# A change to a kernel

A Trainium2 kernel in raw Bass for eight cores. Each change is traced through the code before it is run; then its result is given, and at the end why.

## The inputs

From the reference program:

~~~python
kernel_name = 'mk_dlrm_tower_d1_rec_r8_3e640b'
~~~

The reference program's inputs, by name, type and shape, before any split over the cores:

~~~text
dense_ctx: float32 [2048, 16]
ids: int32 [2048, 32]
tbl_0: float32 [1250, 64]
tbl_1: float32 [1250, 64]
tbl_2: float32 [1000, 64]
tbl_3: float32 [12500, 64]
tbl_4: float32 [125000, 64]
tbl_5: float32 [1250, 64]
tbl_6: float32 [1000, 64]
tbl_7: float32 [1250, 64]
tbl_8: float32 [1250, 64]
tbl_9: float32 [125000, 64]
tbl_10: float32 [1000, 64]
tbl_11: float32 [12500, 64]
tbl_12: float32 [1000, 64]
tbl_13: float32 [1000, 64]
tbl_14: float32 [125000, 64]
tbl_15: float32 [1000, 64]
tbl_16: float32 [1000, 64]
tbl_17: float32 [12500, 64]
tbl_18: float32 [1250, 64]
tbl_19: float32 [1000, 64]
tbl_20: float32 [12500, 64]
tbl_21: float32 [1000, 64]
tbl_22: float32 [1250, 64]
tbl_23: float32 [1000, 64]
tbl_24: float32 [1000, 64]
tbl_25: float32 [1000, 64]
tbl_26: float32 [1250, 64]
tbl_27: float32 [1250, 64]
tbl_28: float32 [12500, 64]
tbl_29: float32 [12500, 64]
tbl_30: float32 [1000, 64]
tbl_31: float32 [1000, 64]
W_top1: float32 [512, 512]
b_top1: float32 [512]
W_top2: float32 [512, 256]
b_top2: float32 [256]
W_top3: float32 [256, 1]
L0_rec_kernel: float32 [64, 496, 64]
~~~

## The kernel

This version passes the check below. Lines that stand in the diff are not repeated here, as marked.

~~~python
from contextlib import ExitStack
import numpy as np
# ... lines 3 to 9 stand in the diff
ACT = mybir.ActivationFunctionType
CORES = 8
BATCH, FIELDS, DIM, DENSE = 2048, 32, 64, 16
H1, H2 = 512, 256
N = BATCH // CORES
# ... lines 15 to 34 stand in the diff
LOOKUP_PARTITIONS = LOOKUP_ROWS // LOOKUP_CHUNKS
ORDER = [f for f in range(FIELDS) if all(f not in pair for pair in LOOKUP_FIELDS.values())]
for phase, pair in LOOKUP_FIELDS.items():
    ORDER[2 * phase:2 * phase] = pair
# ... lines 39 to 130 stand in the diff
            return ctx.enter_context(nc.sbuf_tensor(name, shape, dt))
        def psum(name, shape):
# ... lines 133 to 165 stand in the diff
        e_ps = psum("e_ps", [128, 2, N])
        h1_ps = psum("h1_ps", [128, 2, N])
        ident_loaded = sem("ident_loaded")
        sel_loaded = sem("sel_loaded")
        idx_loaded = sem("idx_loaded")
# ... lines 171 to 191 stand in the diff
        pool_multiplied = sem("pool_multiplied")
        items_summed = sem("items_summed")
        z_stored = sem("z_stored")
        h1_formed = sem("h1_formed")
        h1_stored = sem("h1_stored")
        h2_formed = sem("h2_formed")
        h2_stored = sem("h2_stored")
# ... lines 199 to 206 stand in the diff
            return prod[:, i // 2 % (PROD_SLOTS // 2), :, i % 2, :]
# ... lines 208 to 322 stand in the diff
                pe.wait_ge(lookups_loaded[n], 2 * 16)
                for j in range(LOOKUP_CHUNKS):
                    pe.wait_ge(one_hot_ready, n * LOOKUP_CHUNKS + j + 1)
                    for field, here in enumerate(HALVES):
                        last = nc.tensor.matmul(e_out(p)[here], looked_in[:, n, field, j],
                                                one_hot[:, n, j, field],
# ... lines 329 to 389 stand in the diff
            def h1_step(n, b, starts):
                return nc.tensor.matmul(h1_out(n), w1_sb[:, b, n * 128:(n + 1) * 128], z_sb[:, b, :],
                                        start=starts and b == 0 and n % 2 == 0,
                                        stop=b == Z_BLOCKS - 1 and n % 2 == 1)
# ... lines 394 to 412 stand in the diff
                    for n in range(H1_BLOCKS):
                        last = h1_step(n, b, False)
# ... lines 415 to 538 stand in the diff
                     ).then_inc(h1_stored, 1)
            for j in range(H2_BLOCKS):
                act.wait_ge(h2_formed, j + 1)
                relu(h2_sb[:, j, :], t_ps[:, 0, 2 * j, :], b2_sb[:, j:j + 1]).then_inc(h2_stored, 1)
            act.wait_ge(y_formed, 1)
            nc.scalar.copy(y_sb[:], t_ps[0:1, 1, 0, :]).then_inc(y_stored, 1)
            act.wait_ge(y_stored, 1)
            act.dma_start(y_out, y_sb[:]).then_inc(y_written, 16)
            act.wait_ge(y_written, 16)
def kernel(**inputs):
    from concourse.bass_utils import run_bass_kernel_spmd
    nc = bass.Bass("TRN2", target_bir_lowering=False)
    repeated, per_core = {}, {}
    def declare(name, shape, dtype):
        return nc.dram_tensor(name, shape, mybir.dt.from_np(dtype), kind="ExternalInput").ap()
    def give(name, array):
        repeated[name] = np.ascontiguousarray(array)
        return declare(name, array.shape, array.dtype)
    def give_split(name, array):
        per_core[name] = np.ascontiguousarray(array)
        return declare(name, array.shape[1:], array.dtype)
    ordered = np.asarray(inputs["ids"])[:, ORDER]
    ids = ordered.reshape(CORES, SUBS, 128, FIELDS)
    ids = give_split("ids_in", ids.transpose(0, 2, 3, 1).reshape(CORES, 128, FIELDS * SUBS))
    wanted = ordered[:, [2 * p + field for p in LOOKUP_PHASES for field in range(2)]]
# ... lines 564 to 594 stand in the diff
~~~

## The check

Each version is built for the chip and then run in the instruction-level simulator with its race detector on. The run must end, and the outputs must be finite and agree with the reference within bounds. A version can fail by a data race, a semaphore race, a deadlock, NaN or inf, wrong values, a read of memory that it has not written, or a refusal by the build. The simulator fills memory that was never written with NaN and refuses most reads of bytes that still belong to an earlier tile. The race detector takes semaphore waits and drains, with what follows from them, as order. Queue order serves between TensorE's matmuls and transposes, except in the row-tile case below; on another engine it does not order a compute instruction's write after an earlier compute instruction's read, whatever the distance. It also counts as data races, when nothing orders them, two engines on one PSUM bank and 32-partition quadrant, reads included; two matmuls from different row tiles of one tiling mode into one bank and quadrant; and two Pool instructions in which different Q7 cores both read or both write the same 16 partitions, the cores being counted from each operand's start partition. A wait on an engine's compute instruction covers its earlier compute instructions. Most reads of SBUF or PSUM bytes last written under another tensor's name are refused, padding included.

## Change 1, to the kernel above

~~~diff
--- before.py
+++ after.py
@@ -3,7 +3,6 @@
 import concourse.bass as bass
 from concourse import mybir
 F32 = mybir.dt.float32
-F32R = mybir.dt.float32r
 I32 = mybir.dt.int32
 U32 = mybir.dt.uint32
 ALU = mybir.AluOpType
@@ -15,20 +14,11 @@
 SUBS = N // 128
 PAIRS = FIELDS * (FIELDS - 1) // 2
 PHASES = FIELDS // 2
-Z_ROWS_ALL = PAIRS + DENSE
-Z_BLOCKS = Z_ROWS_ALL // 128
+Z_BLOCKS = (PAIRS + DENSE) // 128
+Z_BANKS = Z_BLOCKS // 2
 H1_BLOCKS, H2_BLOCKS = H1 // 128, H2 // 128
-PIECE = 1024
-LOAD = 2 * PIECE
-K_COLS = PAIRS * DIM
-K_LOADS = -(-K_COLS // LOAD)
-LAST_WIDTH = (K_COLS - (K_LOADS - 1) * LOAD) // 2
-STAGE_SLOTS = 8
-MOVING_SLOTS = 4
 T_SLOTS = 2
 PROD_SLOTS = 8
-RAW_SLOTS, LO_SLOTS = 4, 3
-K_SLOTS = 8
 LOOKUP_FIELDS = {0: (2, 6), 2: (10, 12)}
 LOOKUP_PHASES = list(LOOKUP_FIELDS)
 LOOKUP_ROWS, LOOKUP_CHUNKS = 1000, 8
@@ -39,92 +29,66 @@
 def pair_row(r, c):
     r, c = sorted((ORDER[r], ORDER[c]))
     return r * (FIELDS - 1) - r * (r - 1) // 2 + c - r - 1
+def units_in_order():
+    units = []
+    for m in range(1, PHASES):
+        left = list(range(m))
+        if len(units) % 2:
+            units.append((m, left.pop(min(1, m - 1))))
+        if len(left) % 2:
+            left = left[1:] + left[:1] if left[0] == 0 else left
+        units += [(m, k) for k in left]
+    return units
+UNITS = units_in_order()
+TAILS = PHASES // 2
+K_COLS = len(UNITS) * 2 * DIM
+def unit_col(m, k):
+    return (m * (m - 1) // 2 + k) * 2 * DIM
+def tail_col(t):
+    return K_COLS + t * DIM
 def plan():
-    k_order, at = [], {}
-    for m in range(PHASES):
-        if m % 2:
-            for n in (m - 1, m):
-                at[(2 * n, 2 * n + 1)] = len(k_order) * DIM
-                k_order.append((2 * n, 2 * n + 1))
-        for k in ([m - 1] if m % 2 else []) + list(range(m - m % 2)):
-            for c in (2 * m, 2 * m + 1):
-                for r in (2 * k, 2 * k + 1):
-                    at[(r, c)] = len(k_order) * DIM
-                    k_order.append((r, c))
-    items = []
-    for m in range(PHASES):
-        if m % 2:
-            chunks = [(at[(2 * m - 2, c)], 2 * DIM, c) for c in (2 * m, 2 * m + 1)]
-            chunks += [(at[(2 * n, 2 * n + 1)], DIM, 2 * n + 1) for n in (m - 1, m)]
-            items.append({"m": m, "k": m - 1, "tail": m // 2, "chunks": chunks})
-        for k in range(0, m - 1, 2):
-            chunks = [(at[(2 * kk, c)], 2 * DIM, c) for kk in (k, k + 1) for c in (2 * m, 2 * m + 1)]
-            items.append({"m": m, "k": k, "tail": None, "chunks": chunks})
-    z_rows = [None] * Z_ROWS_ALL
-    per_bank = 2 * len(items) // Z_BLOCKS
-    for i, item in enumerate(items):
-        bank, s = divmod(i, per_bank)
-        for q, (_, columns, c) in enumerate(item["chunks"]):
-            row = 128 * (2 * bank + s % 2) + 32 * q + 2 * (s // 2)
-            if columns == DIM:
-                z_rows[row] = pair_row(c - 1, c)
-                z_rows[row + 1] = PAIRS + 2 * item["tail"] + q - 2
+    items = [(b[0], (a, b), None) for a, b in zip(UNITS[::2], UNITS[1::2])]
+    half = max(i for i, item in enumerate(items) if item[0] <= PHASES // 2 - 1) + 1
+    items.insert(half, (PHASES // 2 - 1, None, 0))
+    items.append((PHASES - 1, None, 1))
+    z_rows = [None] * (Z_BLOCKS * 128)
+    for i, (_, units, group) in enumerate(items):
+        bank, place = divmod(i // 2, 16)
+        for q in range(4):
+            row = 128 * (2 * bank + i % 2) + 32 * q + 2 * place
+            if units is None:
+                t = 4 * group + q
+                z_rows[row] = pair_row(4 * t, 4 * t + 1)
+                z_rows[row + 1] = pair_row(4 * t + 2, 4 * t + 3)
             else:
-                k = item["k"] + (q // 2 if item["tail"] is None else 0)
+                m, k = units[q % 2]
+                c = 2 * m + q // 2
                 z_rows[row] = pair_row(2 * k, c)
                 z_rows[row + 1] = pair_row(2 * k + 1, c)
-    assert sorted(z_rows) == list(range(Z_ROWS_ALL))
-    return k_order, items, z_rows
+    for j in range(2):
+        for q in range(4):
+            for e in range(2):
+                z_rows[128 * (2 + j) + 32 * q + 30 + e] = PAIRS + 8 * j + 2 * q + e
+    assert sorted(z_rows) == list(range(PAIRS + DENSE))
+    return items, z_rows
 HALVES = (slice(0, 64), slice(64, 128))
-K_ORDER, ITEM_LIST, Z_ROWS = plan()
+ITEM_LIST, Z_ROWS = plan()
 ITEMS = len(ITEM_LIST)
-Z_BANKS = Z_BLOCKS // 2
-ITEMS_PER_BANK = ITEMS // Z_BANKS
-LAST_ITEM = [max(i for i, x in enumerate(ITEM_LIST) if m in {c // 2 for _, _, c in x["chunks"]})
-             for m in range(PHASES)]
-LOADS_OF = [sorted({col // LOAD for col, _, _ in x["chunks"]}) for x in ITEM_LIST]
-LAST_ITEM_OF_LOAD = [max(i for i in range(ITEMS) if load in LOADS_OF[i]) for load in range(K_LOADS)]
-TENSOR_STEPS = """
-    T1 U2 T2 T3 F0 U4 T4 U4 T5 U2 F1 F2 U4 F3 T6 S0 F4 F5 S2 F6 T7 F7 S4 F8 F9 T8 S6 F10 F11 S8 F12
-    F13 T9 S10 F14 T10 F15 S12 F16 F17 S14 F18 F19 S16 T11 F20 T12 F21 S18 F22 F23 S20 F24 F25 S22
-    F26 F27 T13 T14 S24 F28 F29 S26 F30 F31 S28 F32 F33 S30 F34 F35 T15 S32 F36 F37 S34 F38 F39 S36
-    F40 F41 S38 F42 F43 H F44 F45 S40 F46 F47 S42 F48 F49 S44 F50 F51 S46 F52 F53 S48 F54 F55 S50
-    F56 F57 S52 F58 F59 S54 F60 F61 S56 F62 F63 S58 S60 S62
-"""
-VECTOR_STEPS = """
-    O4 O5 K0 E0 O6 O7 E1 K1 K2 M0 E2 E3 E4 M1 E5 M2 M3 E6 M4 K3 M5 M6 M7 E7 M8 M9 E8 M10 M11 K4 M12
-    K5 M13 M14 E9 M15 E10 M16 M17 K6 M18 M19 M20 M21 E11 M22 M23 K7 M25 E12 M26 M27 E13 M28 M29 M30
-    M31 E14 M33 M34 M35 E15 M36 M37 M38 M39 K11 M41 M42 M43 M44 M46 M47 M48 M49 M50 M51 M53 M54 M55
-    M56 M58 M59 M60 M61 M62 M63
-"""
-SCALAR_STEPS = """
-    K0 K1 E0 E1 L0 K2 L1 E2 E3 E4 L2 L3 E5 E6 K3 E7 K4 E8 K5 E9 E10 K6 E11 E12 K7 P24 K8 E13 K9 E14
-    P32 K10 Z0 E15 K11 P40 K12 P45 K13 K14 P52 K15 P57 Z1
-"""
-SYNC_STEPS = """
-    R2 P0 P1 P2 D4 R3 D5 R4 D6 P3 R5 D7 W D8 P4 P5 R6 D9 D10 P6 R7 D11 R8 P7 D12 R9 D13 P8 R10 P9
-    D14 R11 P10 D15 R12 P11 R13 P12 R14 P13 P14 R15 P15
-"""
-POOL_STEPS = """
-    M24 K8 K9 M32 K10 M40 K12 M45 K13 K14 M52 K15 M57
-"""
-POOL_ITEMS = [24, 32, 40, 45, 52, 57]
-EARLY = 4
-def vector_items(i):
+FIRST_ITEM = [min(i for i, x in enumerate(ITEM_LIST) if x[0] >= m) for m in range(PHASES)]
+POOL_ITEMS = [34, 38, 42, 46, 50, 54]
+H_AT = 48
+def transpose_before(item):
+    return [p for p in range(1, PHASES)
+            if max(0, FIRST_ITEM[p] - (0 if p < 5 else 1 if p < 7 else 3)) == item]
+def by_vector(i):
     return i + 1 - sum(j <= i for j in POOL_ITEMS)
-def wait_multiplied(engine, i, by_vector, by_pool):
+def wait_multiplied(engine, i, vector_sem, pool_sem):
     if i in POOL_ITEMS:
-        engine.wait_ge(by_pool, POOL_ITEMS.index(i) + 1)
+        engine.wait_ge(pool_sem, POOL_ITEMS.index(i) + 1)
     else:
-        engine.wait_ge(by_vector, vector_items(i))
-def uppers(p):
-    return 4 * min(p, EARLY) + 2 * max(0, p - EARLY)
-def placed_with(p):
-    return 2 * sum(x >= EARLY for x in range(p % MOVING_SLOTS, p + 1, MOVING_SLOTS))
-def steps(order):
-    return [(step[0], int(step[1:] or 0)) for step in order.split()]
-def dlrm_tower(nc, ids, lookup_ids, lookup_rows, tables, kernel, w1, b1, w2, b2, w3, dense, sel_in,
-               ident_in, y_out):
+        engine.wait_ge(vector_sem, by_vector(i))
+def dlrm_tower(nc, ids, lookup_ids, lookup_rows, tables, k_phases, k_tails, w1, b1, w2, b2, w3, dense,
+               sel_in, ident_in, y_out):
     ctx = ExitStack()
     with ctx:
         def sb(name, shape, dt=F32):
@@ -133,33 +97,29 @@
             return ctx.enter_context(nc.psum_tensor(name, shape, F32))
         def sem(name):
             return ctx.enter_context(nc.semaphore(name))
-        k_raw = sb("k_raw", [128, RAW_SLOTS, PIECE])
-        k_lo = sb("k_lo", [128, LO_SLOTS, PIECE], F32R)
-        k_split = sb("k_split", [128, K_SLOTS, LOAD], F32R)
+        k_sb = sb("k_sb", [128, K_COLS + TAILS * DIM])
         idx = sb("idx", [128, PHASES * 2 * SUBS], I32)
         wanted = sb("wanted", [LOOKUP_PARTITIONS, len(LOOKUP_PHASES), 2, N], I32)
         row_of = sb("row_of", [LOOKUP_PARTITIONS, LOOKUP_CHUNKS])
-        stage = sb("stage", [128, STAGE_SLOTS, SUBS, 2, DIM])
+        stage = sb("stage", [128, PHASES, SUBS, 2, DIM])
+        looked_in = sb("looked_in", [LOOKUP_PARTITIONS, len(LOOKUP_PHASES), 2, LOOKUP_CHUNKS, DIM])
         e_t = sb("e_t", [128, PHASES, N])
-        moving = sb("moving", [128, MOVING_SLOTS, 2, 2, N], F32R)
+        e_tail = sb("e_tail", [128, TAILS, N])
         prod = sb("prod", [128, PROD_SLOTS // 2, 4, 2, N])
         one_hot = prod[0:LOOKUP_PARTITIONS].rearrange("p a q j n -> p (a q j) n").rearrange(
             "p (l c f) n -> p l c f n", c=LOOKUP_CHUNKS, f=2)
         t_sb = sb("t_sb", [128, 4, N])
-        lone = sb("lone", [DIM + 1, PHASES, N])
         w1_sb = sb("w1_sb", [128, Z_BLOCKS, H1])
-        looked_in = w1_sb[0:LOOKUP_PARTITIONS].rearrange("p b (x d) -> p (b x) d", d=DIM).rearrange(
-            "p (l f c) d -> p l f c d", f=2, c=LOOKUP_CHUNKS)
         w2_sb = sb("w2_sb", [128, H1_BLOCKS, H2])
         w3_sb = sb("w3_sb", [128, H2_BLOCKS])
         b1_sb = sb("b1_sb", [128, H1_BLOCKS])
         b2_sb = sb("b2_sb", [128, H2_BLOCKS])
         z_sb = sb("z_sb", [128, Z_BLOCKS, N])
-        layers = stage.rearrange("p a s f d -> p (a s f d)").rearrange("p (b n) -> p b n", n=N)
-        h1_sb = layers[:, 0:H1_BLOCKS]
-        h2_sb = layers[:, H1_BLOCKS:H1_BLOCKS + H2_BLOCKS]
+        dense_sb = sb("dense_sb", [128, 2, N])
+        h1_sb = sb("h1_sb", [128, H1_BLOCKS, N])
+        h2_sb = sb("h2_sb", [128, H2_BLOCKS, N])
         y_sb = sb("y_sb", [1, N])
-        sel = sb("sel", [128, 94])
+        sel = sb("sel", [128, 62])
         ident = sb("ident", [128, 128])
         t_ps = psum("t_ps", [128, T_SLOTS, 4, N])
         z_ps = psum("z_ps", [128, Z_BANKS, 2, N])
@@ -171,21 +131,14 @@
         wanted_loaded = sem("wanted_loaded")
         lookups_loaded = [sem(f"lookups_loaded{p}") for p in LOOKUP_PHASES]
         one_hot_ready = sem("one_hot_ready")
+        k_loaded = [sem(f"k_loaded{m}") for m in range(PHASES)]
+        dense_zeroed = sem("dense_zeroed")
+        dense_loaded = sem("dense_loaded")
         mlp_weights_loaded = sem("mlp_weights_loaded")
-        raw_loaded = [sem(f"raw_loaded{s}") for s in range(RAW_SLOTS)]
-        hi_rounded = sem("hi_rounded")
-        hi_placed = sem("hi_placed")
-        lo_formed = [sem(f"lo_formed{s}") for s in range(LO_SLOTS)]
-        lo_placed = [sem(f"lo_placed{s}") for s in range(LO_SLOTS)]
-        gathered = [sem(f"gathered{s}") for s in range(STAGE_SLOTS)]
-        slots_granted = sem("slots_granted")
+        gathered = [sem(f"gathered{p}") for p in range(PHASES)]
         transposed = sem("transposed")
         e_t_ready = sem("e_t_ready")
-        e_upper_ready = sem("e_upper_ready")
-        e_lower_ready = sem("e_lower_ready")
-        e_copied = sem("e_copied")
-        e_placed = [sem(f"e_placed{s}") for s in range(MOVING_SLOTS)]
-        dense_loaded = sem("dense_loaded")
+        e_tail_ready = sem("e_tail_ready")
         items_formed = sem("items_formed")
         items_multiplied = sem("items_multiplied")
         items_copied = sem("items_copied")
@@ -199,8 +152,6 @@
         y_formed = sem("y_formed")
         y_stored = sem("y_stored")
         y_written = sem("y_written")
-        def width(load):
-            return PIECE if load < K_LOADS - 1 else LAST_WIDTH
         def e_out(p):
             return (e_ps, h1_ps)[p % 2][:, 0, :]
         def prod_slot(i):
@@ -208,115 +159,74 @@
         def by_pairs(chunks):
             return chunks.rearrange("p (a b) n -> p a b n", b=2)
         def rows_of(i):
-            k = ITEM_LIST[i]["k"]
-            return e_t[:, k:k + 2, :].unsqueeze(2).to_broadcast([128, 2, 2, N])
-        def wait_lower(engine, load):
-            engine.wait_ge(lo_formed[load % LO_SLOTS], load // LO_SLOTS + 1)
-        def split_k(engine, compute, load):
-            if load >= LO_SLOTS:
-                engine.wait_ge(lo_placed[load % LO_SLOTS], load // LO_SLOTS * 32)
-            engine.wait_ge(hi_rounded, load + 1)
-            compute.tensor_tensor(
-                k_lo[:, load % LO_SLOTS, 0:width(load)], k_raw[:, load % RAW_SLOTS, 0:width(load)],
-                k_split[:, load % K_SLOTS, 0:width(load)], ALU.subtract
-            ).then_inc(lo_formed[load % LO_SLOTS], 1)
+            _, units, group = ITEM_LIST[i]
+            if units is None:
+                return by_pairs(e_tail[:, 4 * group:4 * group + 4, :])
+            first, second = units[0][1], units[1][1]
+            return e_t[:, first:second + 1:second - first, :].unsqueeze(1).to_broadcast([128, 2, 2, N])
         block = ctx.enter_context(nc.Block())
         @block.gpsimd
         def _(pool):
+            nc.gpsimd.memset(dense_sb[:], 0.0).then_inc(dense_zeroed, 1)
             pool.wait_ge(idx_loaded, 16)
             for p in range(PHASES):
                 if p in LOOKUP_PHASES:
                     continue
-                if p >= STAGE_SLOTS:
-                    pool.wait_ge(transposed, p - STAGE_SLOTS + 1)
-                pool.sem_inc(slots_granted, 1)
                 for field in range(2):
                     for sub in range(SUBS):
                         column = (p * 2 + field) * SUBS + sub
                         pool.indirect_dma_start(
-                            stage[:, p % STAGE_SLOTS, sub, field, :], None,
-                            tables[2 * p + field],
+                            stage[:, p, sub, field, :], None, tables[2 * p + field],
                             bass.IndirectOffsetOnAxis(
                                 ap=idx[:, column:column + 1].bitcast(U32), axis=0),
-                        ).then_inc(gathered[p % STAGE_SLOTS], 16)
-            def multiply(i):
-                pool.wait_ge(items_summed, i - PROD_SLOTS + 1)
-                pool.wait_ge(items_copied, POOL_ITEMS.index(i) + 1)
+                        ).then_inc(gathered[p], 16)
+            for n, i in enumerate(POOL_ITEMS):
+                pool.wait_ge(items_summed, i // 2 * 2 - PROD_SLOTS + 2)
+                pool.wait_ge(items_copied, n + 1)
                 nc.gpsimd.tensor_tensor(
                     by_pairs(prod_slot(i)), by_pairs(t_sb[:]), rows_of(i), ALU.mult
                 ).then_inc(pool_multiplied, 1)
-            for step, n in steps(POOL_STEPS):
-                if step == "M":
-                    multiply(n)
-                else:
-                    split_k(pool, nc.gpsimd, n)
         @block.sync
         def _(sp):
-            def place_embeddings(p):
-                sp.wait_ge(e_lower_ready, 2 * (p + 1))
-                for field, here in enumerate(HALVES):
-                    parts = moving[:, p % MOVING_SLOTS, field].bitcast(F32)
-                    sp.dma_start(parts[HALVES[1 - field]], parts[here]
-                                 ).then_inc(e_placed[p % MOVING_SLOTS], 16)
-            def load_raw(load):
-                slot = load % RAW_SLOTS
-                if load > 1:
-                    sp.wait_ge(raw_loaded[(load - 1) % RAW_SLOTS], ((load - 1) // RAW_SLOTS + 1) * 16)
-                if load >= RAW_SLOTS:
-                    sp.wait_ge(hi_placed, load - RAW_SLOTS + 1)
-                    wait_lower(sp, load - RAW_SLOTS)
-                sp.dma_start(k_raw[:, slot, 0:width(load)], kernel[load, :, 0:width(load)]
-                             ).then_inc(raw_loaded[slot], 16)
-            def place_lower(load):
-                wait_lower(sp, load)
-                for piece in range(2):
-                    to = k_split[HALVES[1 - piece], load % K_SLOTS,
-                                 piece * width(load):(piece + 1) * width(load)]
-                    source = k_lo[HALVES[piece], load % LO_SLOTS, 0:width(load)]
-                    sp.dma_start(to.bitcast(F32), source.bitcast(F32)
-                                 ).then_inc(lo_placed[load % LO_SLOTS], 16)
             def load_tables(n):
                 for field in range(2):
                     sp.dma_start(looked_in[:, n, field], tables[2 * LOOKUP_PHASES[n] + field].rearrange(
                         "(p j) d -> p j d", j=LOOKUP_CHUNKS)).then_inc(lookups_loaded[n], 16)
-            def load_weights():
-                sp.wait_ge(transposed, LOOKUP_PHASES[-1] + 1)
-                for to, source in ((w1_sb, w1), (w2_sb, w2), (w3_sb, w3), (b1_sb, b1), (b2_sb, b2)):
-                    sp.dma_start(to[:], source).then_inc(mlp_weights_loaded, 16)
+            def load_k(m):
+                sp.dma_start(k_sb[:, unit_col(m, 0):unit_col(m, m)], k_phases[m]
+                             ).then_inc(k_loaded[m], 16)
             sp.dma_start(idx[:], ids).then_inc(idx_loaded, 16)
+            sp.dma_start(row_of[:], lookup_rows).then_inc(wanted_loaded, 16)
             sp.dma_start(wanted.rearrange("p l f n -> p (l f) n"), lookup_ids.unsqueeze(0).to_broadcast(
                 [LOOKUP_PARTITIONS, 2 * len(LOOKUP_PHASES), N])).then_inc(wanted_loaded, 16)
-            sp.dma_start(row_of[:], lookup_rows).then_inc(wanted_loaded, 16)
             load_tables(0)
-            load_raw(0)
-            load_raw(1)
             sp.dma_start(ident[:], ident_in).then_inc(ident_loaded, 16)
+            load_tables(1)
+            for m in range(1, 5):
+                load_k(m)
             sp.dma_start(sel[:], sel_in).then_inc(sel_loaded, 16)
-            sp.dma_start(lone[DIM:DIM + 1], dense).then_inc(dense_loaded, 16)
-            load_tables(1)
-            for step, n in steps(SYNC_STEPS):
-                if step == "R":
-                    load_raw(n)
-                elif step == "P":
-                    place_lower(n)
-                elif step == "D":
-                    place_embeddings(n)
-                else:
-                    load_weights()
+            sp.wait_ge(dense_zeroed, 1)
+            for q in range(4):
+                sp.dma_start(dense_sb[32 * q + 30:32 * q + 32], dense[q]).then_inc(dense_loaded, 16)
+            for m in range(5, 8):
+                load_k(m)
+            sp.dma_start(k_sb[:, K_COLS:], k_tails).then_inc(k_loaded[0], 16)
+            for m in range(8, PHASES):
+                load_k(m)
+            for to, source in ((w1_sb, w1), (w2_sb, w2), (w3_sb, w3), (b1_sb, b1), (b2_sb, b2)):
+                sp.dma_start(to[:], source).then_inc(mlp_weights_loaded, 16)
         @block.tensor
         def _(pe):
             def transpose_phase(p):
                 if p > 1:
-                    pe.wait_ge(e_upper_ready, uppers(p - 1))
+                    pe.wait_ge(e_tail_ready, p - 1)
                 if p in LOOKUP_PHASES:
                     look_up(p)
                     return
-                slot = p % STAGE_SLOTS
-                gathers = sum(x not in LOOKUP_PHASES for x in range(slot, p + 1, STAGE_SLOTS))
-                pe.wait_ge(gathered[slot], gathers * 2 * SUBS * 16)
+                pe.wait_ge(gathered[p], 2 * SUBS * 16)
                 for sub in range(SUBS):
                     last = nc.tensor.transpose(e_out(p)[:, sub * 128:(sub + 1) * 128],
-                                               stage[:, slot, sub].rearrange("p f d -> p (f d)"), ident[:])
+                                               stage[:, p, sub].rearrange("p f d -> p (f d)"), ident[:])
                 last.then_inc(transposed, 1)
             def look_up(p):
                 n = LOOKUP_PHASES.index(p)
@@ -329,61 +239,41 @@
                                                 start=j == 0, stop=j == LOOKUP_CHUNKS - 1)
                 last.then_inc(transposed, 1)
             def form(i):
-                item = ITEM_LIST[i]
-                for load in LOADS_OF[i]:
-                    pe.wait_ge(hi_placed, load + 1)
-                    pe.wait_ge(lo_placed[load % LO_SLOTS], (load // LO_SLOTS + 1) * 32)
-                m = item["m"]
-                if m < EARLY:
-                    pe.wait_ge(e_copied, m + 1)
-                else:
-                    pe.wait_ge(e_placed[m % MOVING_SLOTS], placed_with(m) * 16)
+                phase, units, group = ITEM_LIST[i]
+                slot = i % T_SLOTS
+                pe.wait_ge(e_t_ready, phase + 1)
                 if i >= T_SLOTS:
                     wait_multiplied(pe, i - T_SLOTS, items_multiplied, items_copied)
-                for q, (col, columns, c) in enumerate(item["chunks"]):
-                    load, at = divmod(col, LOAD)
-                    for part in range(2):
-                        last = nc.tensor.matmul(
-                            t_ps[0:columns, i % T_SLOTS, q, :],
-                            k_split[:, load % K_SLOTS, at:at + columns],
-                            moving[:, (c // 2) % MOVING_SLOTS, c % 2, part, :],
-                            start=(part == 0), stop=(part == 1))
+                if units is None:
+                    pe.wait_ge(k_loaded[0], 16)
+                    for q in range(4):
+                        t = 4 * group + q
+                        col = tail_col(t)
+                        for odd, here in enumerate(HALVES):
+                            rows, m = HALVES[1 - odd], 2 * t + odd
+                            last = nc.tensor.matmul(t_ps[here, slot, q, :], k_sb[rows, col:col + DIM],
+                                                    e_t[rows, m, :], start=q % 2 == 0, stop=q % 2 == 1)
+                else:
+                    for m in sorted({m for m, _ in units}):
+                        pe.wait_ge(k_loaded[m], 16)
+                    for b, (m, k) in enumerate(units):
+                        col = unit_col(m, k)
+                        for a, rows in enumerate(HALVES):
+                            last = nc.tensor.matmul(t_ps[:, slot, 2 * a + b, :],
+                                                    k_sb[rows, col:col + 2 * DIM], e_t[rows, m, :],
+                                                    start=b == 0, stop=b == 1)
                 last.then_inc(items_formed, 1)
             def sum_two(i):
                 if i == 0:
                     pe.wait_ge(sel_loaded, 16)
-                    pe.wait_ge(dense_loaded, 16)
-                bank, s = divmod(i, ITEMS_PER_BANK)
-                selector = slice(30 - s, 62 - s)
-                start, stop = s == 0, s == ITEMS_PER_BANK - 2
+                bank, place = divmod(i // 2, 16)
+                selector = sel[:, 30 - 2 * place:62 - 2 * place]
                 two = prod[:, i // 2 % (PROD_SLOTS // 2)]
-                if i == ITEMS - 2:
-                    for j in range(2):
-                        wait_multiplied(pe, i + j, items_multiplied, pool_multiplied)
-                        for q in range(4):
-                            last = nc.tensor.matmul(z_ps[32 * q:32 * q + 32, bank, j], sel[:, selector],
-                                                    two[:, q, j], start=False, stop=j == 1)
-                    last.then_inc(items_summed, 2)
-                    return
                 for j in range(2):
                     wait_multiplied(pe, i + j, items_multiplied, pool_multiplied)
-                tails = [ITEM_LIST[i + j]["tail"] for j in range(2)]
                 for q in range(4):
-                    if q < 2 or tails == [None, None]:
-                        last = nc.tensor.matmul(z_ps[32 * q:32 * q + 32, bank], sel[:, selector],
-                                                two[:, q], start=start, stop=stop)
-                        continue
-                    out = z_ps[32 * q:32 * q + 32, bank]
-                    if start:
-                        nc.tensor.matmul(out.rearrange("p j (a n) -> p (j a) n", n=128), sel[:, 62:94],
-                                         ident[:].unsqueeze(1).to_broadcast([128, 2 * SUBS, 128]),
-                                         start=True, stop=False)
-                    for j, tail in enumerate(tails):
-                        rows, source = 128, two[:, q, j, :]
-                        if tail is not None:
-                            rows, source = DIM + 1, lone[:, 2 * tail + q - 2, :]
-                        last = nc.tensor.matmul(out[:, j, :], sel[0:rows, selector], source,
-                                                start=False, stop=stop and j == 1)
+                    last = nc.tensor.matmul(z_ps[32 * q:32 * q + 32, bank], selector, two[:, q],
+                                            start=place == 0, stop=place == 15 or i == ITEMS - 2)
                 last.then_inc(items_summed, 2)
             def h1_out(n):
                 return (h1_ps, e_ps)[n // 2][:, n % 2, :]
@@ -394,19 +284,10 @@
             def h1_first_half():
                 pe.wait_ge(mlp_weights_loaded, 5 * 16)
                 pe.wait_ge(z_stored, 2)
-                pe.wait_ge(e_upper_ready, uppers(PHASES))
+                pe.wait_ge(e_tail_ready, PHASES)
                 for n in range(H1_BLOCKS):
                     for b in range(Z_BLOCKS // 2):
                         h1_step(n, b, True)
-            def h2_out(j):
-                return t_ps[:, 0, 2 * j, :]
-            def h2_step(b):
-                pe.wait_ge(h1_stored, b + 1)
-                for j in range(H2_BLOCKS):
-                    last = nc.tensor.matmul(h2_out(j), w2_sb[:, b, j * 128:(j + 1) * 128],
-                                            h1_sb[:, b, :], start=b == 0, stop=b == H1_BLOCKS - 1)
-                    if b == H1_BLOCKS - 1:
-                        last.then_inc(h2_formed, 1)
             def mlp_end():
                 for b in range(Z_BLOCKS // 2, Z_BLOCKS):
                     pe.wait_ge(z_stored, b + 1)
@@ -415,124 +296,84 @@
                         if b == Z_BLOCKS - 1 and n % 2:
                             last.then_inc(h1_formed, 2)
                 for b in range(H1_BLOCKS):
-                    h2_step(b)
+                    pe.wait_ge(h1_stored, b + 1)
+                    for j in range(H2_BLOCKS):
+                        last = nc.tensor.matmul(t_ps[:, 0, 2 * j, :], w2_sb[:, b, j * 128:(j + 1) * 128],
+                                                h1_sb[:, b, :], start=b == 0, stop=b == H1_BLOCKS - 1)
+                        if b == H1_BLOCKS - 1:
+                            last.then_inc(h2_formed, 1)
                 for j in range(H2_BLOCKS):
                     pe.wait_ge(h2_stored, j + 1)
                     last = nc.tensor.matmul(t_ps[0:1, 1, 0, :], w3_sb[:, j:j + 1], h2_sb[:, j, :],
                                             start=j == 0, stop=j == H2_BLOCKS - 1)
                 last.then_inc(y_formed, 1)
-            def keep_warm(matmuls):
-                for _ in range(matmuls):
-                    nc.tensor.matmul(z_ps[:, 1, 0, 0:128], ident[:], ident[:], start=True, stop=True)
             look_up(0)
             pe.wait_ge(ident_loaded, 16)
-            for step, n in steps(TENSOR_STEPS):
-                if step == "T":
-                    transpose_phase(n)
-                elif step == "F":
-                    form(n)
-                elif step == "S":
-                    sum_two(n)
-                elif step == "U":
-                    keep_warm(n)
-                else:
+            for i in range(ITEMS):
+                for p in transpose_before(i):
+                    transpose_phase(p)
+                if i == H_AT:
                     h1_first_half()
+                form(i)
+                if i % 2 and i > 1:
+                    sum_two(i - 3)
+            sum_two(ITEMS - 2)
             mlp_end()
         @block.vector
         def _(dve):
-            def e_lower(p):
-                for field, here in enumerate(HALVES):
-                    dve.wait_ge(e_upper_ready, uppers(p) + field + 1)
-                    parts = moving[here, p % MOVING_SLOTS, field]
-                    nc.vector.tensor_tensor(parts[:, 1, :], e_t[here, p, :], parts[:, 0, :],
-                                            ALU.subtract).then_inc(e_lower_ready, 1)
             def multiply(i):
-                item = ITEM_LIST[i]
-                k, slot, target = item["k"], i % T_SLOTS, prod_slot(i)
                 if i >= PROD_SLOTS:
-                    dve.wait_ge(items_summed, i - PROD_SLOTS + 1)
-                dve.wait_ge(e_t_ready, item["m"] + 1)
+                    dve.wait_ge(items_summed, i // 2 * 2 - PROD_SLOTS + 2)
+                if ITEM_LIST[i][1] is None:
+                    dve.wait_ge(e_tail_ready, ITEM_LIST[i][0] + 1)
+                else:
+                    dve.wait_ge(e_t_ready, ITEM_LIST[i][0] + 1)
                 dve.wait_ge(items_formed, i + 1)
-                if item["tail"] is None:
-                    nc.vector.tensor_tensor(
-                        by_pairs(target), by_pairs(t_ps[:, slot]), rows_of(i), ALU.mult
-                    ).then_inc(items_multiplied, 1)
-                else:
-                    nc.vector.tensor_tensor(
-                        target[:, 0:2, :], t_ps[:, slot, 0:2, :],
-                        e_t[:, k:k + 1, :].to_broadcast([128, 2, N]), ALU.mult)
-                    nc.vector.tensor_tensor(
-                        lone[0:DIM, k:k + 2, :], t_ps[0:DIM, slot, 2:4, :], e_t[0:DIM, k:k + 2, :],
-                        ALU.mult).then_inc(items_multiplied, 1)
-            def want(n):
-                n, part = divmod(n, LOOKUP_CHUNKS // 2)
-                for j in (2 * part, 2 * part + 1):
+                nc.vector.tensor_tensor(
+                    by_pairs(prod_slot(i)), by_pairs(t_ps[:, i % T_SLOTS]), rows_of(i), ALU.mult
+                ).then_inc(items_multiplied, 1)
+            dve.wait_ge(wanted_loaded, 2 * 16)
+            for n in range(len(LOOKUP_PHASES)):
+                for j in range(LOOKUP_CHUNKS):
                     for field in range(2):
                         last = nc.vector.tensor_scalar(one_hot[:, n, j, field], wanted[:, n, field],
                                                        row_of[:, j:j + 1], None, ALU.is_equal)
                     last.then_inc(one_hot_ready, 1)
-            dve.wait_ge(wanted_loaded, 2 * 16)
-            for part in range(LOOKUP_CHUNKS // 2):
-                want(part)
-            for step, n in steps(VECTOR_STEPS):
-                if step == "E":
-                    e_lower(n)
-                elif step == "K":
-                    split_k(dve, nc.vector, n)
-                elif step == "O":
-                    want(n)
-                else:
-                    multiply(n)
+            for i in range(ITEMS):
+                if i not in POOL_ITEMS:
+                    multiply(i)
+            dve.wait_ge(dense_loaded, 4 * 16)
+            dve.wait_ge(items_summed, ITEMS)
+            for j in range(2):
+                nc.vector.tensor_tensor(z_sb[:, 2 + j, :], z_ps[:, 1, j, :], dense_sb[:, j, :], ALU.add
+                                        ).then_inc(z_stored, 1)
         @block.scalar
         def _(act):
-            def split_k(load):
-                act.wait_ge(raw_loaded[load % RAW_SLOTS], (load // RAW_SLOTS + 1) * 16)
-                if load >= K_SLOTS:
-                    act.wait_ge(items_formed, LAST_ITEM_OF_LOAD[load - K_SLOTS] + 1)
-                raw, first, second = (k_raw[:, load % RAW_SLOTS, 0:width(load)], slice(0, width(load)),
-                                      slice(width(load), 2 * width(load)))
-                nc.scalar.copy(k_split[:, load % K_SLOTS, first], raw).then_inc(hi_rounded, 1)
-                nc.scalar.copy(k_split[HALVES[1], load % K_SLOTS, second], raw[HALVES[1]]
-                               ).then_inc(hi_placed, 1)
-            def e_upper(p):
+            def copy_phase(p):
                 act.wait_ge(transposed, p + 1)
                 nc.scalar.copy(e_t[:, p, :], e_out(p)).then_inc(e_t_ready, 1)
-                if p >= MOVING_SLOTS:
-                    act.wait_ge(items_formed, LAST_ITEM[p - MOVING_SLOTS] + 1)
-                for across in range(2 if p < EARLY else 1):
-                    for field, here in enumerate(HALVES):
-                        there = HALVES[field ^ across]
-                        nc.scalar.copy(moving[there, p % MOVING_SLOTS, field, 0, :], e_out(p)[here]
-                                       ).then_inc(e_upper_ready, 1)
-            def copy_lower(p):
-                for field, here in enumerate(HALVES):
-                    act.wait_ge(e_lower_ready, 2 * p + field + 1)
-                    last = nc.scalar.copy(moving[HALVES[1 - field], p % MOVING_SLOTS, field, 1, :],
-                                          moving[here, p % MOVING_SLOTS, field, 1, :])
-                last.then_inc(e_copied, 1)
+                here = HALVES[p % 2]
+                nc.scalar.copy(e_tail[here, p // 2, :], e_out(p)[here]).then_inc(e_tail_ready, 1)
             def copy_item(i):
                 n = POOL_ITEMS.index(i)
                 act.wait_ge(items_formed, i + 1)
                 if n > 0:
                     act.wait_ge(pool_multiplied, n)
                 nc.scalar.copy(t_sb[:], t_ps[:, i % T_SLOTS]).then_inc(items_copied, 1)
+            def store_first_bank():
+                act.wait_ge(items_summed, 32)
+                for j in range(2):
+                    nc.scalar.copy(z_sb[:, j, :], z_ps[:, 0, j]).then_inc(z_stored, 1)
             def relu(to, source, bias):
                 return nc.scalar.activation(to, source, ACT.Relu, bias=bias)
-            def store_z(bank):
-                act.wait_ge(items_summed, (bank + 1) * ITEMS_PER_BANK)
-                for j in range(2):
-                    nc.scalar.copy(z_sb[:, 2 * bank + j, :], z_ps[:, bank, j]).then_inc(z_stored, 1)
-            for step, n in steps(SCALAR_STEPS):
-                if step == "E":
-                    e_upper(n)
-                elif step == "L":
-                    copy_lower(n)
-                elif step == "K":
-                    split_k(n)
-                elif step == "P":
-                    copy_item(n)
-                else:
-                    store_z(n)
+            copy_phase(0)
+            for i in range(ITEMS):
+                for p in transpose_before(i):
+                    copy_phase(p)
+                if i in POOL_ITEMS:
+                    copy_item(i)
+                if i == 35:
+                    store_first_bank()
             for n in range(H1_BLOCKS):
                 act.wait_ge(h1_formed, n + 1)
                 relu(h1_sb[:, n, :], (h1_ps, e_ps)[n // 2][:, n % 2, :], b1_sb[:, n:n + 1]
@@ -564,31 +405,32 @@
     wanted = give_split("lookup_ids_in", wanted.reshape(CORES, N, -1).transpose(0, 2, 1))
     rows = np.arange(LOOKUP_ROWS, dtype=np.float32).reshape(LOOKUP_PARTITIONS, LOOKUP_CHUNKS)
     rows = give("lookup_rows_in", rows)
-    dense = np.asarray(inputs["dense_ctx"]).reshape(CORES, N, DENSE // 2, 2)
-    dense = give_split("dense_in", dense.transpose(0, 2, 3, 1).reshape(CORES, 1, DENSE, N))
+    dense = np.asarray(inputs["dense_ctx"]).reshape(CORES, N, 2, 4, 2)
+    dense = give_split("dense_in", dense.transpose(0, 3, 4, 2, 1))
     tables = [give(f"table_{f}", np.asarray(inputs[f"tbl_{f}"])) for f in ORDER]
     k = np.asarray(inputs["L0_rec_kernel"])
-    k = np.concatenate([k[:, pair_row(r, c), :] if ORDER[r] < ORDER[c] else k[:, pair_row(r, c), :].T
-                        for r, c in K_ORDER], axis=1)
-    loads = np.zeros((K_LOADS, 2, DIM, PIECE), k.dtype)
-    for load in range(K_LOADS):
-        width = PIECE if load < K_LOADS - 1 else LAST_WIDTH
-        for piece in range(2):
-            start = load * LOAD + piece * width
-            loads[load, piece, :, :width] = k[:, start:start + width]
-    k = give("kernel_in", loads.reshape(K_LOADS, 128, PIECE))
+    def weights(r, c):
+        pair = k[:, pair_row(r, c), :]
+        return pair if ORDER[r] < ORDER[c] else pair.T
+    k_phases = [None]
+    for m in range(1, PHASES):
+        halves = [np.concatenate([weights(r, c) for r in range(2 * m)], axis=1) for c in (2 * m, 2 * m + 1)]
+        k_phases.append(give(f"k{m}_in", np.concatenate(halves)))
+    k_tails = give("k_tails_in", np.concatenate(
+        [np.concatenate([weights(4 * t + 3, 4 * t + 2) for t in range(TAILS)], axis=1),
+         np.concatenate([weights(4 * t, 4 * t + 1) for t in range(TAILS)], axis=1)]))
     w1 = give("w1_in", np.asarray(inputs["W_top1"])[Z_ROWS].reshape(Z_BLOCKS, 128, H1).transpose(1, 0, 2))
     b1 = give("b1_in", np.asarray(inputs["b_top1"]).reshape(H1_BLOCKS, 128).T)
     w2 = give("w2_in", np.asarray(inputs["W_top2"]).reshape(H1_BLOCKS, 128, H2).transpose(1, 0, 2))
     b2 = give("b2_in", np.asarray(inputs["b_top2"]).reshape(H2_BLOCKS, 128).T)
     w3 = give("w3_in", np.asarray(inputs["W_top3"]).reshape(H2_BLOCKS, 128).T)
-    sel = np.zeros((128, 94), np.float32)
+    sel = np.zeros((128, 62), np.float32)
     sel[0:64, 30] = 1.0
     sel[64:128, 31] = 1.0
     sel = give("sel_in", sel)
     ident = give("ident_in", np.eye(128, dtype=np.float32))
     y = nc.dram_tensor("y_out", (1, N), F32, kind="ExternalOutput").ap()
-    dlrm_tower(nc, ids, wanted, rows, tables, k, w1, b1, w2, b2, w3, dense, sel, ident, y)
+    dlrm_tower(nc, ids, wanted, rows, tables, k_phases, k_tails, w1, b1, w2, b2, w3, dense, sel, ident, y)
     in_maps = [{**repeated, **{name: a[core] for name, a in per_core.items()}} for core in range(CORES)]
     result = run_bass_kernel_spmd(nc, in_maps, core_ids=list(range(CORES)))
     return np.concatenate([result.results[core]["y_out"].reshape(N, 1) for core in range(CORES)])
~~~

### Trace

1. The hunks, in order.
   - Constants: F32R, the load and slot constants and the step strings go. `Z_BANKS = 2` is kept, and `T_SLOTS = 2`, `PROD_SLOTS = 8` stay.
   - `units_in_order`, `plan`, `unit_col`, `tail_col`: new item order and z rows.
   - `FIRST_ITEM`, `POOL_ITEMS`, `H_AT = 48`, `transpose_before`: the schedule is now computed.
   - Buffers: the k_raw/k_lo/k_split/moving/lone group becomes `k_sb`, `e_tail`, `dense_sb`. stage has 16 slots. looked_in, h1_sb and h2_sb are their own tensors.
   - Semaphores: `k_loaded[m]`, `dense_zeroed`, `e_tail_ready` and `gathered` per phase are new.
   - Pool: memset, gathers, six multiplies. SP: direct loads.
   - PE: fp32 matmuls on 64-row halves, `sum_two`, H at a fixed item. DVE: multiplies, then the second z bank. ACT: `copy_phase`, `copy_item`, `store_first_bank`.
   - Host: k_phases, k_tails, dense layout, sel 62 wide.

2. Units by hand.
   - m=1 gives (1,0). m=2 has odd length, so it pops k=1: (2,1),(2,0). m=3 pops 1: (3,1),(3,0),(3,2). m=4 gives k 0..3, total 10.
   - m=5 rotates to 1,2,3,4,0, total 15. m=6 pops 1, then 2,3,4,5,0, total 21. m=7 pops 1, then 0,2,3,4,5,6, total 28.
   - The parity pattern repeats every four m, to 120 units. Every pair has second k above first: (0,1), (0,1), (0,2), and so on.
   - Is the step in `e_t[:, first:second + 1:second - first, :]` ever zero or negative? No. The slice always holds two entries.

3. Items: 60 pairs. The last one with phase ≤ 7 is item 13 (units 26, 27), so the tail goes in at 14 and the other tail at the end. ITEMS = 62. z rows: 62*8 = 496 plus 16 dense rows at place 15 of bank 1 make 512, which satisfies the assert.

4. Operand pairing.
   - Phase weights hold `weights(r, c)` with c = 2m in the lower half and 2m+1 in the upper. Chunk 2a+b is c = 2m+a, unit b, and `units[q % 2]`, `c = 2 * m + q // 2` agree.
   - Tail, odd=0: upper rows of phase 2t are field 4t+1, with weights (4t,4t+1). The product uses e_tail lower, field 4t. Odd=1 pairs 4t+2 with 4t+3. Both match z_rows.

5. Row tiles in `form`. A t_ps slot is 4096 B, two banks. In a unit item, row half a writes chunks 2a and 2a+1, which is bank a only, so two row tiles never share a bank. In a tail item both halves share a bank but write `here` = different quadrants. `start` on the first chunk clears bits for its own bank and quadrants, and the second chunk finds clear bits and overwrites, as the Trainium skill's PSUM page describes. No collision.

6. Space: k_sb 63488, stage 16384, looked_in 8192, e_t 16384, e_tail 8192, prod 32768, w1 8192, and about 26 KB for the rest. That makes roughly 180 KB, well under 208 KiB. PSUM: 4+2+1+1 = 8 banks. Fits.

7. Where are the transposes issued?
   - `FIRST_ITEM[m]` is the first item whose phase ≥ m. For m=1,2: item 0. m=3: 1. m=4: 3. m=5: 5. m=6: 7. m=7: 10. m=8: 15 (after the insertion). m=12: 34. m=13: 40. m=14: units 90,91, item 45, plus one is 46.
   - m=15: m ≤ 14 gives 105 units, so unit 104 is (14,0) and unit 105 is (15,1). They form pair 52, index 53 after the tail at 14.
   - With the lead of 3: phase 12 at 31, 13 at 37, 14 at 43, 15 at 53 - 3 = 50.

8. Early waits on PE.
   - `transpose_phase(p)` waits `e_tail_ready` p-1, and ACT gives it in the same item order.
   - At i=3 `sum_two(0)` gives items_summed 2, which DVE's item 8 needs (8-8+2 = 2).
   - Pool item 34 needs 28, reached by `sum_two(26)` at i=29. ACT's `store_first_bank` at 35 needs 32, from `sum_two(30)` at i=33. These all clear.

9. Item 48 on PE. `transpose_before(48)` is empty. Then `if i == H_AT: h1_first_half()` runs. It waits `mlp_weights_loaded` 80 (SP has no obstacle), `z_stored` 2 (ACT's bank 0, step 8), and `pe.wait_ge(e_tail_ready, PHASES)`, that is 16.
   - Who can bring e_tail_ready to 16? Only `copy_phase`, one increment per phase. ACT's `copy_phase(15)` first does `act.wait_ge(transposed, p + 1)` = 16.
   - `transposed` by then: `look_up(0)` plus phases 1 to 14 = 15. The sixteenth comes from `transpose_phase(15)`, which PE issues at i=50, behind this wait in its own program.
   - So e_tail_ready stays at 15 and PE stops for ever. Does any other increment exist? None in the printed lines: DVE only waits on this semaphore.

10. Is the index of step 7 off by enough to save it? Phase 15 would have to be at item 48 or earlier, a lead of 5 where the code has 3. The count of 105 units below m=15 is fixed by `range(m)` summed over 1..14, so it stands.

11. Remaining places.
   - z_stored is incremented by both ACT and DVE. DVE's come only after items_summed 62, behind PE's wait for 2, so the wait for 2 has one source.
   - prod over one_hot: DVE's item 0 waits `items_formed` 1, issued after both lookups on PE, so the alias is ordered.
   - dense_sb: Pool memset, SP waits `dense_zeroed`, DVE waits 4*16. Ordered.
   - t_sb: ACT waits `pool_multiplied` n before rewriting it. Ordered.
   - e_out reuse: PE waits e_tail_ready, the later of ACT's two copies. Ordered.

12. Weighing. Space, layout, row tiling and the orders before item 48 hold, so no fault is met earlier. The circular wait at item 48 (PE waits for phase 15's copy, ACT waits for phase 15's transpose, PE issues that at item 50) is independent of timing. The forecast is a deadlock.

Verdict before the run: it deadlocks (chance of passing: 3 in 100).

### Result

The version deadlocked.

~~~text
DeadlockException: Deadlock detected!
simulate(): machine quiescent with 5 timeline(s) still parked — deadlock:
  Core 0: ACT waits for PE, PE waits for ACT.
  Core 0: ACT is stuck at I-1312 (EventSemaphore, just before kernel.py:354): transposed (Sem142) is 15 and must be >= 16. PE I-838 (Matmult, kernel.py:228) would add 1, but comes 32 instructions after I-806, where PE is stuck.
  Core 0: PE is stuck at I-806 (EventSemaphore, just before kernel.py:281): e_tail_ready (Sem144) is 15 and must be >= 16. ACT I-1314 (TensorCopy, kernel.py:356) would add 1, but comes 2 instructions after I-1312, where ACT is stuck.
  Core 0: SP is stuck at I-1350 (EventSemaphore, just after kernel.py:217): barrier_Pool_Activation_PE_DVE_SP_release (Sem97) is 0 and must be >= 1. PL I-1353 (EventSemaphore) would add 4, but comes 8 instructions after I-173, where PL is stuck.
  Core 0: PL is stuck at I-173 (EventSemaphore, just before kernel.py:186): items_copied (Sem147) is 4 and must be >= 5. ACT I-1317 (TensorCopy, kernel.py:362) would add 1, but comes 5 instructions after I-1312, where ACT is stuck; 1 more instruction would add to it.
  Core 0: DVE is stuck at I-1201 (EventSemaphore, just before kernel.py:332): items_formed (Sem145) is 48 and must be >= 49. PE I-821 (Matmult, kernel.py:262) would add 1, but comes 15 instructions after I-806, where PE is stuck; 13 more instructions would add to it.
~~~

## Trying a fix

Step 9 found this circular wait: PE stops in `h1_first_half()` with `e_tail_ready` at 15 of 16, ACT with `transposed` at 15 of 16. H must follow `transpose_phase(15)`. Item 50 is the earliest place, and its transposes precede the `H_AT` test.

~~~diff
--- before.py
+++ after.py
@@ -77,5 +77,5 @@
 FIRST_ITEM = [min(i for i, x in enumerate(ITEM_LIST) if x[0] >= m) for m in range(PHASES)]
 POOL_ITEMS = [34, 38, 42, 46, 50, 54]
-H_AT = 48
+H_AT = 50
 def transpose_before(item):
     return [p for p in range(1, PHASES)
~~~

At item 50 PE issues `transpose_phase(15)` before H, and ACT runs `copy_phase(15)` before `copy_item(50)`, so both counts reach 16. ACT's earlier `copy_item(46)` needs 47 formed items, and PE has formed 50. H now writes `e_ps` and `h1_ps` after the last transpose. The remaining risk is a fault in items 48 to 61 or the layers after them, which the run never reached; the orders there hold on reading. Chance of passing: 90 in 100.

The patched version passed the check.

The run confirms that H at item 50 lets phase 15 pass, and that items 48 to 61 and the layers after them complete with the check's bounds met; the patched version was not run on a chip. The patch cures the fault and keeps the wait. It gives up only the place of H two items earlier. A lead of 5 for phase 15 in `transpose_before` is the other place to mend, not run here.

## Why change 1 failed

The deciding rule comes from the code and the message: an engine stopped at a wait does not reach its later instructions, so the transpose on which the full count depends has to come first in the PE program.

Before the change, `TENSOR_STEPS` listed `T15` ahead of `H`, so the wait in `h1_first_half()` could always be met. The wait protects `e_ps` and `h1_ps`, which H1 overwrites.

A chip would hang too. The Trainium skill's page on debugging hangs lists an unsatisfiable set of semaphore waits as a usual cause.

The trace in hindsight. The forecast was right, by the right cause. The deciding steps 7, 9 and 10 hold: the place of phase 15, the circular wait and the lead that would have avoided it. A lead of 5 would have been enough, since transposes come first within an item.

The first result confirms the early waits of step 8 up to item 47, and the reported `items_copied` of 4 fits Pool items 34, 38, 42 and 46. The patched version, which differs only in `H_AT`, then supports steps 3 to 6 and 11 for the layout, row tiles, space and buffer reuse under this check.

To carry over. When a computed schedule replaces explicit step lists, work out the item index at which the last producer is issued, and compare it with the item at which the same engine waits for the full count that depends on it.
